# A change to a kernel

A Trainium2 kernel in raw Bass. Each change is traced through the code before it is run; then its result is given, and at the end why.

## The inputs

From the reference program:

~~~python
kernel_name = 'mk_decoder_postln_d4_seqx_r8_6c4b97'
~~~

The reference program's inputs, by name, type and shape:

~~~text
x: float32 [128, 64, 128]
ctx_1024: float32 [128, 64, 128]
itok_Bx1xSx1_0_63: int32 [128, 1, 64, 1]
mask_BxS2_ik0: int32 [128, 64]
L0_attn_wq: float32 [128, 128]
L0_attn_wk: float32 [128, 128]
L0_attn_wv: float32 [128, 128]
L0_attn_wo: float32 [128, 128]
L0_xattn_q_norm_w: float32 [8]
L0_xattn_k_norm_w: float32 [8]
L0_xattn_proj_w: float32 [128, 128]
L0_xattn_proj_b: float32 [128]
L0_ffn_router_weight: float32 [128, 8]
L0_ffn_w1: float32 [8, 128, 352]
L0_ffn_w2: float32 [8, 176, 128]
L1_attn_Wq: float32 [1024, 128]
L1_attn_Wk: float32 [256, 128]
L1_attn_Wv: float32 [256, 128]
L1_attn_Wo: float32 [128, 1024]
L1_xattn_Wq: float32 [128, 128]
L1_xattn_bq: float32 [128]
L1_xattn_Wk: float32 [128, 128]
L1_xattn_bk: float32 [128]
L1_xattn_Wv: float32 [128, 128]
L1_xattn_bv: float32 [128]
L1_xattn_Wo: float32 [128, 128]
L1_xattn_bo: float32 [128]
L1_ffn_in_proj_w: float32 [384, 128]
L1_ffn_in_proj_b: float32 [384]
L1_ffn_out_proj_w: float32 [128, 128]
L1_ffn_out_proj_b: float32 [128]
L1_ffn_ln1_g: float32 [128]
L1_ffn_ln1_b: float32 [128]
L1_ffn_ln2_g: float32 [128]
L1_ffn_ln2_b: float32 [128]
L1_ffn_w_group: float32 [128, 4]
L1_ffn_b_group: float32 [4]
L1_ffn_w_expert: float32 [4, 128, 2]
L1_ffn_b_expert: float32 [4, 2]
L1_ffn_w1: float32 [8, 128, 256]
L1_ffn_b1: float32 [8, 256]
L1_ffn_w2: float32 [8, 256, 128]
L1_ffn_b2: float32 [8, 128]
L2_attn_Wq: float32 [128, 128]
L2_attn_bq: float32 [128]
L2_attn_Wk: float32 [128, 128]
L2_attn_bk: float32 [128]
L2_attn_Wv: float32 [128, 128]
L2_attn_bv: float32 [128]
L2_attn_Wo: float32 [128, 128]
L2_attn_bo: float32 [128]
L2_xattn_Wq: float32 [128, 128]
L2_xattn_bq: float32 [128]
L2_xattn_Wk: float32 [128, 128]
L2_xattn_bk: float32 [128]
L2_xattn_Wv: float32 [128, 128]
L2_xattn_bv: float32 [128]
L2_xattn_Wo: float32 [128, 128]
L2_xattn_bo: float32 [128]
L2_ffn_ln_scale: float32 [128]
L2_ffn_ln_bias: float32 [128]
L2_ffn_attn_w: float32 [128, 128]
L2_ffn_attn_b: float32 [128]
L2_ffn_gate_w: float32 [8, 128]
L2_ffn_w1: float32 [8, 128, 512]
L2_ffn_b1: float32 [8, 512]
L2_ffn_w2: float32 [8, 512, 128]
L2_ffn_b2: float32 [8, 128]
L2_ffn_next_w: float32 [128, 128]
L2_ffn_next_b: float32 [128]
L3_attn_norm1_w: float32 [128]
L3_attn_Wx: float32 [128, 128]
L3_attn_Wy: float32 [128, 128]
L3_attn_conv_w: float32 [4, 128]
L3_attn_conv_b: float32 [128]
L3_attn_Wi: float32 [128, 128]
L3_attn_Wa: float32 [128, 128]
L3_attn_lam: float32 [128]
L3_attn_Wo: float32 [128, 128]
L3_attn_norm2_w: float32 [128]
L3_attn_Wg: float32 [128, 512]
L3_attn_Wu: float32 [128, 512]
L3_attn_Wd: float32 [512, 128]
L3_xattn_ln_q_w: float32 [128]
L3_xattn_ln_q_b: float32 [128]
L3_xattn_w_q: float32 [128, 128]
L3_xattn_b_q: float32 [128]
L3_xattn_ln_k_w: float32 [128]
L3_xattn_ln_k_b: float32 [128]
L3_xattn_w_k: float32 [128, 128]
L3_xattn_b_k: float32 [128]
L3_xattn_ln_v_w: float32 [128]
L3_xattn_ln_v_b: float32 [128]
L3_xattn_w_v: float32 [128, 128]
L3_xattn_b_v: float32 [128]
L3_xattn_ln_o_w: float32 [128]
L3_xattn_ln_o_b: float32 [128]
L3_xattn_w_o: float32 [128, 128]
L3_xattn_b_o: float32 [128]
L3_ffn_W_r: float32 [128, 128]
L3_ffn_W_k: float32 [128, 128]
L3_ffn_W_v: float32 [128, 128]
L3_ffn_mu_r: float32 [128]
L3_ffn_mu_k: float32 [128]
~~~

## The kernel

This version passes the check below. Parts that the changes do not touch are left out, as marked.

~~~python
from contextlib import ExitStack
import numpy as np
import concourse.bass as bass
from concourse import mybir
NB, SEQ, D = 128, 64, 128
HEADS, HD = 16, 8
P = 128
TOK = NB * SEQ
TILES = TOK // P
PAIRS = TILES // 2
BATCH = 512
NBATCH = TOK // BATCH
KVH, GD = 4, 64
HP, HQ = HEADS // 2, HEADS // 4
# ... lines 15 to 22 left out
SQ = ["I", "IQ", "SWAP", "L0q", "L0qs", "L0k", "L0ks", "L0v", "L0o", "L0xo",
# ... lines 24 to 34 left out
        self.sem, self.base = ctx.enter_context(nc.semaphore(name)), 0
# ... lines 36 to 48 left out
def pace(eng, S):
    eng.sem_inc(S["paced"].sem, 1)
# ... lines 51 to 54 left out
    def sb(self, name, shape, dt=F32):
        if name not in self.held:
            self.held[name] = self.enter_context(self.nc.sbuf_tensor(f"{self.layer}_{name}", shape, dt))
        return self.held[name]
# ... lines 59 to 64 left out
        self.mem, self.total, self.drain = mem, total, drain
# ... lines 66 to 68 left out
        self.ok = i is not None or 0 <= c < PAIRS
# ... lines 70 to 79 left out
        self.ok = i is not None or 0 <= c < n
# ... lines 81 to 99 left out
def all_pairs(eng, stages):
    begin, first, ahead = -4, 6, 4
    for n, (slot, drain) in enumerate(stages):
# ... lines 103 to 110 left out
        for c in range(28, PAIRS + drain):
# ... lines 112 to 118 left out
def build(nc, io, out):
    ctx = ExitStack()
    with ctx:
        S = Signals(ctx, nc)
        def sb(name, shape, dt=F32):
            return ctx.enter_context(nc.sbuf_tensor(name, shape, dt))
# ... lines 125 to 127 left out
        W = sb("W", [P, len(SQ), D])
        col = sb("col", [P, len(COL)])
        row = sb("row", [P, len(ROW), D])
# ... lines 131 to 133 left out
        idb = sb("idb", [P, P], BF16)
# ... lines 135 to 137 left out
        maskk = sb("maskk", [P, TILES, SEQ], BF16)
# ... lines 139 to 142 left out
        rowx = sb("rowx", [P, 2, D])
# ... lines 144 to 151 left out
        ident = W[:, SQ.index("I"), :]
# ... lines 153 to 183 left out
        S.advance(dict(zeroed=1))
        def attention(L, q, k, v, o, qs=None, ks=None, bq=None, bqs=None, bk=None, bks=None, bo=None,
                      cq=0, ck=0, cross=False, norm=None, mask=None, ln_o=False, affine=None, keep=None, tally=False, arrive=False, tables=None, follows=None):
            mem = Memory(nc, L) if follows is None else follows.mem
            done_there = {} if follows is None else follows.total
            by_rows = tables is not None
            turned = ks is not None
            turn_c = cross and norm is not None and not by_rows
# ... lines 192 to 202 stand in the diff
            QK = mem.sb("QK", [P, 2, 2, 2 * P])
            KT, QT = QK[:, :, 0, :], QK[:, :, 1, :]
            VS = mem.sb("VS", [P, 2, 4, D]) if by_rows else None
            PR = mem.sb("PR", [P, 2, 4, 2 * HQ, SEQ])
            PT = mem.sb("PT", [P, 2, HP, P])
# ... lines 208 to 210 left out
            OT = mem.sb("OT", [P, 2, 2 * P])
# ... lines 212 to 218 left out
            psS = mem.pb("psS", [P, 4, 2 * HQ, SEQ])
            psP = mem.pb("psP", [P, 2, 4, P])
            psF = mem.pb("psF", [P, 512])
            psB = mem.pb("psB", [P, 512])
            psOT, psJ = psP[:, 0, 0:2, :], psP[:, 1, 0:2, :]
# ... lines 224 to 227 left out
            e = 2 if ln_o else 0
            zero = zeros[:, 0:1]
            GROUPS = ((0, 0, 1), (0, 1, 0), (1, 0, 1), (1, 1, 0))
            def base(name):
                return S[name].base + done_there.get(name, 0)
            def made(eng, name, n):
                if after(n) or done_there.get(name, 0) + n > 0:
# ... lines 235 to 241 stand in the diff
                    return
                eng.wait_ge(S[name].sem, base(name) + (K.h + 1) * each)
            def parity_sem(name, K):
                return S[f"{name}{K.u}"].sem
            def rows_of(K):
                return X[:, bass.ds(K.t, 2), :]
# ... lines 248 to 253 left out
            def count(given, when=True):
                for name, n in given.items():
                    if when:
                        stage.total[name] = stage.total.get(name, 0) + n
            def sync(sp):
                def slot(T):
# ... lines 260 to 263 left out
                    K, N, R_ = T + 2, T + 3, T + 4
                    if (turn_c or tally or by_rows) and R_.ok:
# ... lines 266 to 270 left out
                        sp.dma_start(CS[:, R_.u, :, :], io["ctx"][bass.ds(R_.p * 256, 256), :].rearrange("(t p) d -> p t d", p=P)).then_inc(parity_sem("rows_in", R_), 16)
                    if by_rows and N.ok:
                        made(sp, "o_v", N.p - 1)
                        for a in range(2):
                            pace(sp, S)
                            sp.dma_start(VS[64 * a:64 * a + 64, N.u, :, :], io["ctx"][bass.ds(N.p * 256, 256), :].rearrange("(s k) d -> k s d", s=4)).then_inc(parity_sem("ctx_in", N), 16)
                    if raw and N.ok:
                        made(sp, "f_k", N.p - 1)
                        pace(sp, S)
                        sp.dma_start(CR[:, N.u, :], io["ctxT"][:, bass.ds(N.p * 256, 256)]).then_inc(parity_sem("ctx_in", N), 16)
                    if raw and K.ok:
                        made(sp, "f_v", K.p - 1)
                        pace(sp, S)
                        sp.dma_start(CV[:, K.u, :], io["ctxT"][:, bass.ds(K.p * 256, 256)]).then_inc(parity_sem("side_in", K), 16)
                    if K.ok:
                        made(sp, "k_roped" if turned else "o_k", K.p + 1)
                        pace(sp, S)
# ... lines 288 to 293 stand in the diff
                if arrive:
                    sp.dma_start(W[:, FIRST_W:, :], io["W"][:, FIRST_W:, :]).then_inc(S["weights_rest"].sem, 16)
                    sp.dma_start(row[:, :, :], io["row"].partition_broadcast(P)).then_inc(S["weights_rest"].sem, 16)
                    sp.dma_start(angles[:, :, :], io["angles"]).then_inc(S["weights_rest"].sem, 16)
                    sp.wait_ge(S["weights_rest"].sem, S["weights_rest"].base + 48)
            def rope_product(eng, n, tab):
                parts = RK[:, n].rearrange("p (c s k) -> p c s k", c=2, s=4)
                return eng.tensor_tensor(parts, parts, rope[:, tab:tab + 2, :].unsqueeze(2).to_broadcast([P, 2, 4, SEQ]), ALU.mult)
            def gpsimd(g):
                def rope_rows(N):
# ... lines 304 to 306 left out
                    parity_wait(g, "rows_in", N, 16)
# ... lines 308 to 337 left out
                def slot(T):
# ... lines 339 to 346 left out
                    if F.ok:
# ... lines 348 to 352 left out
                        if not rows_on_dve:
                            nc.gpsimd.tensor_tensor(RB[:, F.u], RB[:, F.u], mv[:, F.u, :, 0:1].to_broadcast([P, 2, D]), ALU.subtract).then_inc(S["mix"].sem, 1)
# ... lines 355 to 357 left out
                            nc.gpsimd.tensor_tensor(rows_of(F), RB[:, F.u], rs[:, F.u, 1, :].unsqueeze(2).to_broadcast([P, 2, D]), ALU.mult).then_inc(S["out_rows"].sem, 1)
                    A = T - 2
                    if ln_o and A.ok:
                        made(g, "normed", A.p + 1)
                        nc.gpsimd.tensor_tensor(ON[:, A.u], ON[:, A.u], rowx[:, 1, :].unsqueeze(1).to_broadcast([P, 2, D]), ALU.add).then_inc(S["o_sum"].sem, 1)
# ... lines 363 to 367 left out
                    J = T - 2 - e
                    if J.ok and bias_row is not None:
                        made(g, "res", J.p - 1)
                        nc.gpsimd.tensor_tensor(XR[:, J.u], rows_of(J), bias_row.unsqueeze(1).to_broadcast([P, 2, D]), ALU.add).then_inc(S["xres"].sem, 1)
                    if N.ok and by_rows:
                        rope_rows(N)
# ... lines 374 to 380 stand in the diff
                            nc.gpsimd.tensor_tensor(CN[:, N.u], CN[:, N.u], stat2[:, bass.ds(N.t, 2), 1:2].to_broadcast([P, 2, D]), ALU.mult).then_inc(S["ctx_normed"].sem, 1)
                        made(g, "f_tx", N.p - 1)
                        if norm == "ln":
                            nc.gpsimd.tensor_tensor(XS[:, N.u], rows_of(N), stat[:, bass.ds(N.t, 2), 1:2].to_broadcast([P, 2, D]), ALU.mult).then_inc(S["xs"].sem, 1)
                        else:
# ... lines 386 to 391 stand in the diff
                        pace(g, S)
                        nc.gpsimd.tensor_tensor(rows_of(U), rows_of(U), affine[0].unsqueeze(1).to_broadcast([P, 2, D]), ALU.mult).then_inc(S["scaled"].sem, 1)
                        made(g, "scaled", U.p + 1)
                        pace(g, S)
                        nc.gpsimd.tensor_tensor(rows_of(U), rows_of(U), affine[1].unsqueeze(1).to_broadcast([P, 2, D]), ALU.add)
                    if tally and N.ok:
                        parity_wait(g, "rows_in", N, 16)
                        mean_squares(N.p, CS[:, N.u], 0, MC[:, N.u, :], "stat_root", "means")
                    M = T + 2
                    if turned and M.ok:
# ... lines 402 to 405 left out
                        parity_wait(g, "keys_in", M - 2, 16 * HQ)
                        nc.gpsimd.tensor_tensor(KT[:, M.u], RK[:, 0, 0:256], RK[:, 0, 256:512], ALU.add).then_inc(S["k_roped"].sem, 1)
# ... lines 408 to 411 left out
                        nc.gpsimd.tensor_tensor(QT[:, M.u], RK[:, 1, 0:256], RK[:, 1, 256:512], ALU.add).then_inc(S["q_roped"].sem, 1)
                    Y = T - 4
                    if tally and Y.ok:
                        made(g, "out_rows", Y.p + 1)
                        mean_squares(Y.p, rows_of(Y), 1, MS[:, Y.u, :], "stat2_root", "means2")
                    yield
                return slot
            def tensor(pe):
# ... lines 420 to 425 stand in the diff
                    if mask is per_tile:
# ... lines 427 to 432 stand in the diff
                                for r in range(4):
                                    nc.tensor.matmul(psS[64 * s:64 * s + 64, r], pick[quarter(r), n, :], causal2[quarter(r), n, :].unsqueeze(1).to_broadcast([32, 2 * HQ, SEQ]),
                                                     start=n == 0, stop=False, skip_group_check=True)
                    for j in range(2):
                        for s in range(2):
                            q4 = 2 * j + s
                            for r in range(4):
                                m = nc.tensor.matmul(psS[64 * s:64 * s + 64, r, j * HQ:(j + 1) * HQ, :], QT[quarter(r), T.u, q4 * SEQ:(q4 + 1) * SEQ], KB[quarter(r), T.u, :, q4, :],
                                                     start=mask is None, stop=True, skip_group_check=True)
                    m.then_inc(S["scores"].sem, 1)
                def fill_turn(M):
                    made(pe, "o_v", M.p - 1)
                    if follows is None and M.i is None and M.p == 1:
                        made(pe, "o_q", 1)
# ... lines 447 to 458 stand in the diff
                    made(pe, "ctx_normed", N.p + 1)
                    made(pe, "o_k", N.p)
                    for n, rows in enumerate((CN, XS)):
                        for a in range(2):
                            m = nc.tensor.transpose(psF[:, (2 * n + a) * P:(2 * n + a + 1) * P], rows[:, N.u, a, :], ident)
                    m.then_inc(S["f_k"].sem, 1)
                def fill_projection(N, s_, w, ws, done):
                    m = nc.tensor.matmul(psF[:, 0:256], w, s_[:, N.u, :], start=True, stop=True)
# ... lines 467 to 469 left out
                def fill_v(M):
                    made(pe, "o_q", reached(M, M.p + 2, PAIRS))
                    if raw:
                        parity_wait(pe, "side_in", M, 16)
# ... lines 474 to 478 left out
                    m.then_inc(S["f_v"].sem, 1)
# ... lines 480 to 485 left out
                def slot(T):
                    A, N, H = T - 1, T + 2, T - 2 - e
# ... lines 488 to 507 left out
                    if N.ok and not by_rows:
                        made(pe, "o_tx", N.p + 1)
                        if raw:
                            parity_wait(pe, "ctx_in", N, 16)
# ... lines 512 to 519 left out
                    if N.ok and not by_rows:
                        made(pe, "o_k", N.p + 1)
                        fill_projection(N, XT, q, qs, "f_q")
                    yield
                    if A.ok:
                        made(pe, "pt_a", 4 * A.p + 2)
                        turn_probs(A, 3)
                    yield
                    if H.ok:
                        made(pe, "ot", H.p + 1)
# ... lines 530 to 537 stand in the diff
                        made(pe, "o_v", A.p + 1)
                        made(pe, "normed", A.p)
                        for j in range(2):
                            made(pe, "pt_a", 4 * A.p + 2 * j + 2)
                            for b in range(HP):
                                for s in range(2):
# ... lines 544 to 547 left out
                    M = T + 1
# ... lines 549 to 552 left out
            def scalar(act):
                def copy_probs(A, g_):
                    j, hb, bank = GROUPS[g_]
                    made(act, "turned", 4 * A.p + g_ + 1)
                    nc.scalar.activation(PT[:, j, 4 * hb:4 * hb + 4, :], psP[:, bank], ACT.Copy).then_inc(S["pt_a"].sem, 1)
                def raw_parts(n, biases):
                    if biases[0] is None:
                        return nc.scalar.activation(RK[:, n, :], psF[:, :], ACT.Copy)
                    nc.scalar.activation(RK[:, n, 0:256], psF[:, 0:256], ACT.Identity, bias=biases[0])
                    return nc.scalar.activation(RK[:, n, 256:512], psF[:, 256:512], ACT.Identity, bias=biases[1])
                def slot(T):
                    A, N, H = T - 1, T + 2, T - 2 - e
                    if H.ok:
                        made(act, "o_turned", H.p + 1)
                        made(act, "proj", H.p - 1)
# ... lines 568 to 580 stand in the diff
                        copy_probs(A, 0)
                    yield
                    if N.ok:
                        made(act, "f_k", N.p + 1)
                        if by_rows:
                            made(act, "scores", N.p - 1)
                            parity_wait(act, "keys_in", N - 2, 16 * HQ)
                            nc.scalar.activation(QK[:, N.u].rearrange("p c t -> p (c t)"), psF[:, :], ACT.Copy).then_inc(S["o_k"].sem, 1)
# ... lines 589 to 591 left out
                        else:
                            parity_wait(act, "keys_in", N - 2, 16 * HQ)
                            nc.scalar.activation(KT[:, N.u, :], psF[:, 0:256], ACT.Identity, bias=bk if bk is not None else zero).then_inc(S["o_k"].sem, 1)
# ... lines 595 to 599 left out
                    if N.ok and not by_rows:
# ... lines 601 to 604 left out
                        else:
                            made(act, "scores", N.p - 1)
                            nc.scalar.activation(QT[:, N.u, :], psF[:, 0:256], ACT.Identity, bias=bq if bq is not None else zero).then_inc(S["o_q"].sem, 1)
# ... lines 608 to 615 left out
                    M = T + 1
                    if M.ok:
                        if by_rows:
                            parity_wait(act, "ctx_in", M, 32)
# ... lines 620 to 631 left out
            def vector(dv):
                def slot(T):
                    if T.ok:
# ... lines 635 to 639 left out
                        nc.vector.tensor_tensor(PR[:, T.u].rearrange("p r h k -> p (r h) k"), sc, mx[:, T.u, :].unsqueeze(2).to_broadcast([P, 2 * HEADS, SEQ]), ALU.subtract).then_inc(S["shifted"].sem, 1)
                    yield
                    M = T + 2
# ... lines 643 to 662 left out
                    if J.ok:
# ... lines 664 to 668 left out
                        nc.vector.tensor_tensor(RB[:, J.u], psJ, XR[:, J.u] if bias_row is not None else rows_of(J), ALU.add).then_inc(S["res"].sem, 1)
# ... lines 670 to 697 left out
                    if A.ok:
                        made(dv, "recip", A.p + 1)
                        made(dv, "o_ready" if ln_o else "o_turned", A.p - 1)
                        nc.vector.tensor_tensor(ON[:, A.u].rearrange("p j (b h d) -> p (j b) h d", h=2, d=HD), o3[:, :, 0:2 * HD].rearrange("p x (h d) -> p x h d", h=2),
                                                rden[:, A.u].unsqueeze(3).to_broadcast([P, 2 * HP, 2, HD]), ALU.mult).then_inc(S["normed"].sem, 1)
                    for V_, mean, st, tallied, rooted in ((T + 2, MC, stat2, "means", "stat_root"), (T - 5, MS, stat, "means2", "stat2_root")):
                        if tally and V_.ok:
                            made(dv, tallied, V_.p + 1)
                            pace(dv, S)
                            nc.vector.reciprocal(st[:, bass.ds(V_.t, 2), :].rearrange("p t h -> p (t h)"), mean[:, V_.u, :]).then_inc(S[rooted].sem, 1)
                    yield
                return slot
            count(dict.fromkeys(("xs", "rstd", "var_eps", "out_rows", "f_k", "o_k", "o_v", "scores", "shifted", "maxed", "probs", "normed",
                                 "recip", "ot", "o_turned", "proj", "res", "bn", "stats"), PAIRS))
            count(dict(turned=4 * PAIRS, pt_a=4 * PAIRS, pv=2 * PAIRS, keys_in0=8 * HQ * PAIRS, keys_in1=8 * HQ * PAIRS))
# ... lines 713 to 722 stand in the diff
            count(dict.fromkeys(("o_sum", "o_bn", "o_stats", "o_eps", "o_rstd", "o_ready"), PAIRS), ln_o)
            stage.sync, stage.gpsimd, stage.tensor, stage.scalar, stage.vector, stage.last = sync, gpsimd, tensor, scalar, vector, last
            return stage
        def run(*stages):
            stages[0].leads = len(stages) > 1
# ... lines 728 to 774 left out
        def batches(eng, slot, depth, ahead=0):
            first = 2
# ... lines 777 to 784 left out
        def routed_experts(L, top, weights, router, bias=None, XO=None, later=None):
            gated, NE, GT = top == 2, 8, 16
            HERE = NBATCH - LATER // TB if later is not None else NBATCH
            PARTS = (16, 32, 16) if gated else (32, 16, 16)
# ... lines 789 to 796 left out
            NB_ = [(top * n * P - NE) // BATCH + NE for n in PARTS]
            first = [sum(NB_[:p]) for p in range(len(PARTS) + 1)]
# ... lines 799 to 835 left out
            XT, SG, G = mem.sb("XT", [P, 2, BATCH]), mem.sb("SG", [P, 2, BATCH]) if gated else None, mem.sb("G", [P, 2, 2, BATCH])
# ... lines 837 to 852 left out
            def made(eng, name, n):
                if n > 0:
                    eng.wait_ge(S[name].sem, S[name].base + n)
# ... lines 856 to 862 left out
            with nc.Block() as block:
                @block.sync
                def _(sp):
# ... lines 866 to 888 left out
                    def expert(J):
# ... lines 890 to 892 left out
                        sp.dma_start(WB[:, J % 4, :], io[weights][bass.ds(which, P), :]).then_inc(S[WEIGHTS_IN[J % 4]].sem, 16)
# ... lines 894 to 916 left out
                def _(g):
# ... lines 918 to 932 left out
                    for p in parts:
# ... lines 934 to 939 left out
                        for b in range(lo, hi):
                            made(g, "mix", b - 3)
                            for t in range(b * TB, (b + 1) * TB):
                                for k in range(top):
                                    nc.gpsimd.indirect_dma_start(out=YG[:, b % 4, k, t % TB, :], out_offset=None, in_=sorted_y[p][:, :],
                                                                 in_offset=bass.IndirectOffsetOnAxis(ap=IDY[:, k, t:t + 1], axis=0)).then_inc(S[GATHERED[b % 4]].sem, 16)
# ... lines 946 to 950 left out
                def _(pe):
# ... lines 952 to 990 left out
                    def first_products(J):
# ... lines 992 to 995 left out
                        if gated:
                            made(pe, "silu", 2 * (J - 1) + 1)
                            nc.tensor.matmul(psH[:, 0, :], WB[:, J % 4, 0:P], XT[:, J % 2, :], start=True, stop=True).then_inc(S["hidden"].sem, 1)
                            made(pe, "g_ready", 2 * (J - 1) + 1)
                            nc.tensor.matmul(psH[:, 1, :], WB[:, J % 4, P:2 * P], XT[:, J % 2, :], start=True, stop=True).then_inc(S["hidden2"].sem, 1)
                            made(pe, "g_ready", 2 * J)
                            nc.tensor.matmul(psH[0:112, 2, :], WB[:, J % 4, 2 * P:2 * P + 112], XT[:, J % 2, :], start=True, stop=True).then_inc(S["hidden"].sem, 1)
                        else:
                            for c in range(2):
                                made(pe, "g_ready", 2 * (J - 1) + c + 1)
                                nc.tensor.matmul(psH[:, c, :], WB[:, J % 4, c * P:(c + 1) * P], XT[:, J % 2, :], start=True, stop=True).then_inc(S["hidden"].sem, 1)
# ... lines 1007 to 1022 left out
                def _(act):
                    for b in range(NBATCH):
                        made(act, "turned", b + 1)
                        made(act, "logits", b - 1)
                        nc.scalar.activation(XT[:, b % 2, :], psX[:, b % 2, :], ACT.Copy).then_inc(S["xt_out"].sem, 1)
# ... lines 1028 to 1031 left out
                    def rows(J):
# ... lines 1033 to 1036 left out
                        nc.scalar.activation(XT[:, J % 2, :], psX[:, J % 2, :], ACT.Copy).then_inc(S["xt_out"].sem, 1)
                    def out_and_store(J):
                        if OUT_ON_ACT:
                            made(act, "expert", J + 1)
                            made(act, STORED[J % 3], 16 * (J // 3))
                            nc.scalar.activation(YB[:, J % 3], psO[:, J % 2], ACT.Copy).then_inc(S["expert_out"].sem, 1)
                        made(act, "expert_out", J + 1)
                        nc.scalar.dma_start(rows_at(sorted_y[part_of[J]], (J - first[part_of[J]]) * BATCH), YB[:, J % 3]).then_inc(S[STORED[J % 3]].sem, 16)
# ... lines 1045 to 1083 left out
                def _(dv):
# ... lines 1085 to 1224 left out
                    def side_work(b):
# ... lines 1226 to 1236 left out
                        nc.vector.tensor_copy(stat2[:, tiles, 0:2], cag[:, :, :]).then_inc(S["side_made"].sem, 1)
# ... lines 1238 to 1352 left out
            def made(self, eng, name, n):
                if n > 0:
                    eng.wait_ge(S[name].sem, S[name].base + n)
# ... lines 1356 to 1445 left out
        def deep_micros(eng, slot, ahead=1):
            first, turns = 4, 5
# ... lines 1448 to 1455 left out
        def expert_blocks():
            FC = 4
# ... lines 1458 to 1460 left out
            XS, XN = mem.sb("XS", [P, 2, TB, D]), mem.sb("XN", [P, 2, TB, D])
            XT, XNT, XA = mem.sb("XT", [P, 2, BATCH]), mem.sb("XNT", [P, 2, BATCH]), mem.sb("XA", [P, 2, BATCH])
            H = mem.sb("H", [P, 2, FC, BATCH])
# ... lines 1464 to 1469 left out
            psF, psB = mem.pb("psF", [P, BATCH]), mem.pb("psB", [P, BATCH])
            psH = mem.pb("psH", [P, 2, BATCH])
            def made(eng, name, n):
                if after(n):
                    eng.wait_ge(S[name].sem, S[name].base + n)
            def mask_in(B):
                return S["side_in1"] if B.u else S["side_in0"]
            with nc.Block() as block:
# ... lines 1478 to 1485 left out
                            got = (S["w_in0"] if B.u == 0 else S["w_in1"]).sem
# ... lines 1487 to 1496 left out
                def _(g):
                    def slot(B):
                        N, E = B + 1, B - 2
# ... lines 1500 to 1511 left out
                def _(pe):
                    def slot(B):
                        A, E = B - 1, B - 2
# ... lines 1515 to 1571 left out
                def _(dv):
                    def slot(B):
                        A, E, G_, N = B - 1, B - 2, B - 3, B + 1
# ... lines 1575 to 1620 left out
                            nc.vector.scalar_tensor_tensor(maskk[:, A.rows, :], KEEP[:, :, :], NEG, causal[:, :].unsqueeze(1).to_broadcast([P, TB, SEQ]), ALU.mult, ALU.add).then_inc(S["side_made"].sem, 1)
# ... lines 1622 to 1626 left out
        def channel_mix():
            mem = Memory(nc, "L3f")
            NSEQ = BATCH // SEQ
            XS = mem.sb("XS", [P, 2, TB, D])
# ... lines 1631 to 1639 left out
            def made(eng, name, n):
                if after(n):
                    eng.wait_ge(S[name].sem, S[name].base + n)
# ... lines 1643 to 1653 left out
            with nc.Block() as block:
                @block.gpsimd
                def _(g):
                    def slot(B):
                        A, E, M = B - 1, B - 2, B + 2
                        if M.ok:
                            made(g, "turned", M.b - 1)
                            nc.gpsimd.tensor_copy(XS[:, M.u], X[:, M.rows, :]).then_inc(S["xs"].sem, 1)
# ... lines 1662 to 1697 left out
                def _(act):
                    def slot(B):
                        N = B + 1
                        if N.ok:
# ... lines 1702 to 1704 left out
                            nc.scalar.activation(XP[:, N.u, :, 1:SEQ], seqs(psT[:, N.u, :])[:, :, 0:SEQ - 1], ACT.Copy).then_inc(S["xt_out"].sem, 1)
# ... lines 1706 to 1717 left out
                def _(dv):
                    def slot(B):
                        A, E, G_ = B - 1, B - 2, B - 3
# ... lines 1721 to 1734 left out
        def recurrent_block():
            FC, CK = 4, 4
# ... lines 1737 to 1744 left out
            XN, UN = mem.sb("XN", [P, 2, TB, D]), mem.sb("UN", [P, 2, TB, D])
            XT, UT = mem.sb("XT", [P, 2, BATCH]), mem.sb("UT", [P, 2, BATCH])
# ... lines 1747 to 1762 left out
            def made(eng, name, n):
                if after(n):
                    eng.wait_ge(S[name].sem, S[name].base + n)
# ... lines 1766 to 1817 left out
            with nc.Block() as block:
                @block.gpsimd
                def _(g):
# ... lines 1821 to 1825 left out
                    def slot(B):
                        N, R_, A, E = B + 1, B - 1, B - 2, B - 3
# ... lines 1828 to 1834 left out
                        if N.ok:
# ... lines 1836 to 1842 left out
                            nc.gpsimd.tensor_tensor(XN[:, N.u], X[:, N.rows, :], ms[:, N.u, 0, :].unsqueeze(2).to_broadcast([P, TB, D]), ALU.mult).then_inc(S["xn"].sem, 1)
# ... lines 1844 to 1854 left out
                def _(pe):
# ... lines 1856 to 1861 left out
                    def slot(B):
                        R_, A, E = B - 1, B - 2, B - 3
                        if B.ok:
# ... lines 1865 to 1871 left out
                            nc.tensor.matmul(psX, Wm("L3Wx"), XT[:, B.u, :], start=True, stop=True).then_inc(S["xb"].sem, 1)
# ... lines 1873 to 1891 left out
                        if B.ok:
                            made(pe, "gates_out", B.b)
                            nc.tensor.matmul(psY, Wm("L3Wy"), XT[:, B.u, :], start=True, stop=True).then_inc(S["yb"].sem, 1)
# ... lines 1895 to 1912 left out
                def _(act):
# ... lines 1914 to 1917 left out
                    def slot(B):
                        R_, A = B - 1, B - 2
                        if B.ok:
                            made(act, "turned", B.b + 1)
                            nc.scalar.activation(XT[:, B.u, :], psT[:, :], ACT.Copy, scale=nw[:, 0:1]).then_inc(S["xt_out"].sem, 1)
# ... lines 1923 to 1927 left out
                        if A.ok:
                            made(act, "turned2", A.b + 1)
                            made(act, "hidden", FC * (A.b - 1))
                            nc.scalar.activation(UT[:, A.u, :], psT[:, :], ACT.Copy, scale=nw[:, 1:2]).then_inc(S["u_out"].sem, 1)
# ... lines 1932 to 1950 left out
                def _(dv):
# ... lines 1952 to 1968 left out
                    def slot(B):
                        N, R_, A, E, G_ = B + 1, B - 1, B - 2, B - 3, B - 4
                        if A.ok:
                            made(dv, "h_rstd", A.b + 1)
                            made(dv, "turned2", A.b - 1)
                            nc.vector.tensor_tensor(UN[:, A.u], H1[:, A.u], ms2[:, A.u, 0, :].unsqueeze(2).to_broadcast([P, TB, D]), ALU.mult).then_inc(S["un"].sem, 1)
# ... lines 1975 to 2051 left out
        def grouped_attention(later):
            QC = HEADS // 2
# ... lines 2054 to 2056 left out
            XS, XT = mem.sb("XS", [P, 2, 2, D]), mem.sb("XT", [P, 2, 2 * P])
# ... lines 2058 to 2062 left out
            OT = mem.sb("OT", [P, 2, QC, SEQ])
            RB, st, ag, rs = mem.sb("RB", [P, 2, D]), mem.sb("st", [P, 2, 6]), mem.sb("ag", [P, 2, 2]), mem.sb("rs", [P, 2, 2])
            psF, psS = mem.pb("psF", [P, 2, 512]), mem.pb("psS", [P, 2, 8, SEQ])
            psP, psO = mem.pb("psP", [P, 2, 4, P]), mem.pb("psO", [P, 2, 4, P])
            psJ = psO[:, 0, 0, :]
# ... lines 2068 to 2084 left out
            def copy_out(eng, N, n):
# ... lines 2086 to 2091 left out
                elif kind == "q":
                    if after(2 * N.p - 2):
                        eng.wait_ge(S["scores"].sem, S["scores"].base + 2 * N.p - 2)
                    dst, src = QT[:, N.u, 2 * k:2 * k + 2, :].rearrange("p c t -> p (c t)"), bank
                elif kind == "k":
                    if after(2 * N.p - 2):
                        eng.wait_ge(S["scores"].sem, S["scores"].base + 2 * N.p - 2)
# ... lines 2099 to 2103 left out
                if act:
                    nc.scalar.activation(dst, src, ACT.Copy).then_inc(S["out_a"].sem, 1)
# ... lines 2106 to 2113 left out
            with nc.Block() as block:
                @block.gpsimd
                def _(g):
                    def slot(T):
                        N, A = T + 2, T - 2
                        later.all_rows(g, T)
                        if T.par == 0 and N.ok:
                            if after((N.p - 2) * NFILL + 1):
                                g.wait_ge(S["front"].sem, S["front"].base + (N.p - 2) * NFILL + 1)
                            nc.gpsimd.tensor_copy(XS[:, N.u], X[:, bass.ds(N.t, 2), :]).then_inc(S["xs"].sem, 1)
# ... lines 2124 to 2134 left out
                def _(pe):
# ... lines 2136 to 2159 left out
                    def slot(T):
                        A = T - 1
                        if T.ok:
# ... lines 2163 to 2166 left out
                            for r in range(2):
                                half_ = slice(64 * r, 64 * r + 64)
                                mk = causal[half_, :].unsqueeze(1).to_broadcast([64, QC, SEQ])
# ... lines 2170 to 2178 left out
                            m.then_inc(S["scores"].sem, 1)
# ... lines 2180 to 2214 left out
                def _(act):
                    def slot(T):
                        A = T - 1
                        copies(act, T, 0)
                        if A.ok:
# ... lines 2220 to 2222 left out
                            nc.scalar.activation(PT[:, 0:4, :], psP[:, 0], ACT.Copy).then_inc(S["pt_a"].sem, 1)
                            act.wait_ge(S["turned_b"].sem, S["turned_b"].base + A.t + 1)
                            nc.scalar.activation(PT[:, 4:8, :], psP[:, 1], ACT.Copy).then_inc(S["pt_b"].sem, 1)
# ... lines 2226 to 2229 left out
                        if A.ok:
# ... lines 2231 to 2233 left out
                            nc.scalar.activation(OT[:, 0, :, :], psQ[:, 0], ACT.Copy).then_inc(S["ot_a"].sem, 1)
# ... lines 2235 to 2238 left out
                def _(dv):
                    def slot(T):
                        A, E = T - 1, T - 2
                        later.all_rows(dv, T)
                        if T.ok:
                            sc = psS[:, :, :, :].rearrange("p b h k -> p (b h) k")
                            dv.wait_ge(S["scores"].sem, S["scores"].base + T.t + 1)
# ... lines 2246 to 2249 left out
                            nc.vector.tensor_tensor(PR[:, T.par].rearrange("p (c r) k -> p r c k", r=2), psS[:, :, :, :],
                                                    mx[:, T.par, :].rearrange("p (r c) -> p r c", r=2).unsqueeze(3).to_broadcast([P, 2, QC, SEQ]), ALU.subtract).then_inc(S["shifted"].sem, 1)
                        copies(dv, T, 0)
                        copies(dv, T, 1)
                        if A.ok:
# ... lines 2255 to 2257 left out
                            nc.vector.tensor_copy(OT[:, 1, :, :], psQ[:, 1]).then_inc(S["ot_b"].sem, 1)
                        copies(dv, T, 2)
                        if T.ok:
# ... lines 2261 to 2267 left out
                            nc.vector.tensor_tensor(PR[:, T.par], PR[:, T.par], rden[:, T.par, 1, :].unsqueeze(2).to_broadcast([P, HEADS, SEQ]), ALU.mult).then_inc(S["normed"].sem, 1)
# ... lines 2269 to 2272 left out
                        if A.ok:
# ... lines 2274 to 2276 left out
                            nc.vector.tensor_tensor(RB[:, A.par, :], psJ, X[:, bass.ds(A.t, 1), :].rearrange("p a d -> p (a d)"), ALU.add).then_inc(S["res"].sem, 1)
# ... lines 2278 to 2284 left out
            S.advance(dict.fromkeys(("scores", "maxed", "shifted", "probs", "turned_a", "turned_b", "pt_a", "pt_b", "pv", "normed",
                                     "ot_a", "ot_b", "proj", "res", "bn", "stats", "var_eps", "rstd", "out_rows", "summed", "recip"), TILES))
            S.advance(dict(grouped_in=96))
            S.advance(dict.fromkeys(("own", "mix", "in_bn", "in_stats", "in_eps", "in_rstd", "late_shift", "late_rows"), LATER))
            S.advance({f"gathered{n}": 32 * len(range(n, LATER, 4)) for n in range(4)})
# ... lines 2290 to 2295 stand in the diff
        run(attention("L0x", None, None, None, Wm("L0xo"), bo=R("L0xb"), cross=True, norm="rms", tables=turn_rows))
        rest = Memory(nc, "rest")
        later = LateRows(rest)
        routed_experts("L0f", 2, "w12a", "rwa", later=later)
        grouped_attention(later)
        rest.close()
# ... lines 2302 to 2308 stand in the diff
        keep.close()
        turning = attention("L2a", Wm("L2q"), Wm("L2k"), Wm("L2v"), Wm("L2o"), qs=Wm("L2qs"), ks=Wm("L2ks"), bq=C("L2bq"), bqs=C("L2bqs"),
                  bk=C("L2bk"), bks=C("L2bks"), bo=rowb[:, 2, :], cq=2, ck=2, mask=static)
        run(turning, attention("L2x", Wm("L2xq"), Wm("L2xk"), Wm("L2xv"), Wm("L2xo"), bq=C("L2xbq"), bk=C("L2xbk"), bo=rowb[:, 3, :], cross=True, follows=turning))
        expert_blocks()
        recurrent_block()
# ... lines 2315 to 2348 left out
    T = lambda n: a[n].T
# ... lines 2350 to 2423 left out
~~~

## The check

Each version is built for the chip and then run in the instruction-level simulator with its race detector on. The run must end, and the outputs must be finite and agree with the reference within bounds. A version can fail by a data race, a semaphore race, a deadlock, NaN or inf, wrong values, a read of memory that it has not written, or a refusal by the build. The simulator fills memory that was never written with NaN and refuses most reads of bytes that still belong to an earlier tile.

## Change 1, to the kernel above

~~~diff
--- before.py
+++ after.py
@@ -192,11 +192,13 @@
             raw = cross and not turn_c and not by_rows
             products_on_dve = tally or ln_o
             rows_on_dve = True
+            MQ = mem.sb("MQ", [P, 2, 2, SEQ], BF16) if mask is by_key else None
             XS = mem.sb("XS", [P, 2, 2, D])
             CS, CN = (mem.sb(n, [P, 2, 2, D]) for n in ("CS", "CN")) if turn_c or tally or by_rows else (None, None)
             XR = mem.sb("XR", [P, 2, 2, D])
-            XT = mem.sb("XT", [P, 2, 2 * P])
-            CT = mem.sb("CT", [P, 2, 2 * P]) if turn_c else None
+            CX = mem.sb("CX", [P, 2, 2, 2 * P]) if turn_c else None
+            XT = CX[:, :, 1, :] if turn_c else mem.sb("XT", [P, 2, 2 * P])
+            CT = CX[:, :, 0, :] if turn_c else None
             CR, CV = (mem.sb(n, [P, 2, 2 * P]) for n in ("CR", "CV")) if raw else (None, None)
             RA = mem.sb("RA", [P, 2, 2, 2 * P]) if by_rows else None
             RK = mem.sb("RK", [P, 2, 512]) if turned else None
@@ -235,7 +237,8 @@
                     eng.wait_ge(S[name].sem, base(name) + n)
             src = (CR if raw else CT) if cross else XT
             srcv = (CV if raw else CT) if cross else XT
-            bias_row = rowx[:, 0, :] if ln_o else bo
+            bias_on_pe = by_rows
+            bias_row = rowx[:, 0, :] if ln_o else None if bias_on_pe else bo
             def parity_wait(eng, name, K, each):
                 name = f"{name}{K.u}"
                 if K.i is None and K.c < 0 and name not in done_there:
@@ -288,6 +291,11 @@
                         made(sp, "scores", K.p - 1)
                         for b in range(HQ):
                             sp.dma_start(KB[b:P:HQ, K.u, b, :, :].rearrange("p s k -> p (s k)"), KT[b:P:HQ, K.u, :]).then_inc(parity_sem("keys_in", K), 16)
+                    if mask is by_key and K.ok:
+                        made(sp, "side_made", 1)
+                        pace(sp, S)
+                        for r in range(4):
+                            sp.dma_start(MQ[32 * r:32 * r + 2, K.u], maskk[0:P:SEQ, bass.ds(K.t, 2), :]).then_inc(parity_sem("w_in", K), 16)
                     yield
                 return slot
             def last(sp):
@@ -374,7 +382,7 @@
                     if N.ok and not by_rows:
                         if turn_c:
                             parity_wait(g, "rows_in", N, 16)
-                            made(g, "f_tc", N.p - 1)
+                            made(g, "f_tx", N.p - 1)
                             pace(g, S)
                             nc.gpsimd.tensor_tensor(CN[:, N.u], CS[:, N.u], stat2[:, bass.ds(N.t, 2), 0:1].to_broadcast([P, 2, D]), ALU.subtract).then_inc(S["ctx_centred"].sem, 1)
                             made(g, "ctx_centred", N.p + 1)
@@ -386,6 +394,8 @@
                             nc.gpsimd.tensor_copy(XS[:, N.u], rows_of(N)).then_inc(S["xs"].sem, 1)
                         if keep is not None:
                             nc.gpsimd.tensor_tensor(keep[0][:, bass.ds(N.t, 2), :], rows_of(N), keep[1].unsqueeze(1).to_broadcast([P, 2, D]), ALU.add)
+                    if mask is by_key and T.i is None and T.c == -4:
+                        nc.gpsimd.memset(MQ[:, :, :, :], 0.0).then_inc(S["side_made"].sem, 1)
                     U = T - 4
                     if U.ok and affine is not None:
                         made(g, "out_rows", U.p + 1)
@@ -420,6 +430,8 @@
                 def scores(T):
                     made(pe, "q_roped" if turned else "o_k" if by_rows else "o_q", T.p + 1)
                     parity_wait(pe, "keys_in", T, 16 * HQ)
+                    if mask is by_key:
+                        parity_wait(pe, "w_in", T, 64)
                     made(pe, "shifted", T.p)
                     quarter = lambda r: slice(32 * r, 32 * r + 32)
                     pace(pe, S)
@@ -427,6 +439,13 @@
                         mk = mask(T).unsqueeze(2).to_broadcast([P, 2, HQ, SEQ])
                         for r in range(4):
                             nc.tensor.matmul(psS[:, r].rearrange("p (j b) k -> p j b k", j=2), idb[:, :], mk, start=True, stop=False, skip_group_check=True)
+                    if mask is by_key:
+                        mk = MQ[:, T.u].unsqueeze(2).to_broadcast([P, 2, HQ, SEQ])
+                        for s in range(2):
+                            for r in range(4):
+                                nc.tensor.matmul(psS[64 * s:64 * s + 64, r].rearrange("p (j b) k -> p j b k", j=2),
+                                                 idb[quarter(r), 32 * r + s:32 * r + s + 1].to_broadcast([32, SEQ]), mk[quarter(r)],
+                                                 start=True, stop=False, skip_group_check=True)
                     if mask is static:
                         for n in range(2):
                             for s in range(2):
@@ -447,12 +466,11 @@
                     if turn_c:
                         made(pe, "ctx_normed", M.p + 1)
                         for a in range(2):
-                            m = nc.tensor.transpose(psF[:, a * P:a * P + P], CN[:, M.u, a, :], ident)
-                        m.then_inc(S["f_tc"].sem, 1)
-                        made(pe, "o_tc", M.p + 1)
+                            nc.tensor.transpose(psF[:, a * P:a * P + P], CN[:, M.u, a, :], ident)
                     made(pe, "xs", M.p + 1)
+                    side = 2 if turn_c else 0
                     for a in range(2):
-                        m = nc.tensor.transpose(psF[:, a * P:a * P + P], XS[:, M.u, a, :], ident)
+                        m = nc.tensor.transpose(psF[:, (side + a) * P:(side + a + 1) * P], XS[:, M.u, a, :], ident)
                     m.then_inc(S["f_tx"].sem, 1)
                 def fill_rows(N):
                     made(pe, "xs", N.p + 1)
@@ -530,8 +548,10 @@
                         made(pe, "pt_a", reached(T, 4 * T.p - 1, 4 * PAIRS))
                         if not A.ok:
                             made(pe, "res", H.p)
+                        if bias_on_pe:
+                            nc.tensor.matmul(psJ, ident, bo.unsqueeze(1).to_broadcast([P, 2, D]), start=True, stop=False, skip_group_check=True)
                         for a in range(2):
-                            m = nc.tensor.matmul(psJ[:, a, :], OT[:, H.u, a * P:a * P + P], o, start=True, stop=True)
+                            m = nc.tensor.matmul(psJ[:, a, :], OT[:, H.u, a * P:a * P + P], o, start=not bias_on_pe, stop=True, skip_group_check=bias_on_pe)
                         m.then_inc(S["proj"].sem, 1)
                     yield
                     if A.ok:
@@ -568,13 +588,12 @@
                         nc.scalar.activation(OT[:, H.u, :], flat(psOT), ACT.Copy).then_inc(S["ot"].sem, 1)
                     yield
                     if N.ok and not by_rows:
+                        made(act, "f_tx", N.p + 1)
+                        made(act, "f_q" if raw else "f_v", N.p - 1)
                         if turn_c:
-                            made(act, "f_tc", N.p + 1)
-                            made(act, "f_v", N.p - 1)
-                            nc.scalar.activation(CT[:, N.u, :], psF[:, 0:256], ACT.Copy).then_inc(S["o_tc"].sem, 1)
-                        made(act, "f_tx", N.p + 1)
-                        made(act, "f_q" if cross else "f_v", N.p - 1)
-                        nc.scalar.activation(XT[:, N.u, :], psF[:, 0:256], ACT.Copy).then_inc(S["o_tx"].sem, 1)
+                            nc.scalar.activation(CX[:, N.u].rearrange("p c t -> p (c t)"), psF[:, :], ACT.Copy).then_inc(S["o_tx"].sem, 1)
+                        else:
+                            nc.scalar.activation(XT[:, N.u, :], psF[:, 0:256], ACT.Copy).then_inc(S["o_tx"].sem, 1)
                     yield
                     if A.ok:
                         made(act, "pv", 2 * A.p)
@@ -713,10 +732,11 @@
             count(dict.fromkeys(("f_tx", "f_q", "f_v", "o_tx", "o_q"), PAIRS), not by_rows)
             count(dict(rope_parts=4 * PAIRS, rope_sums=2 * PAIRS, ctx_normed=PAIRS, rows_in0=8 * PAIRS, rows_in1=8 * PAIRS, ctx_in0=16 * PAIRS, ctx_in1=16 * PAIRS), by_rows)
             count(dict.fromkeys(("q_roped", "k_roped", "gates_out", "gates"), PAIRS), turned)
+            count(dict(side_made=1, w_in0=32 * PAIRS, w_in1=32 * PAIRS), mask is by_key)
             count(dict(xres=PAIRS), bias_row is not None)
             count(dict(mix=PAIRS), not rows_on_dve)
             count(dict(ctx_in0=8 * PAIRS, ctx_in1=8 * PAIRS, side_in0=8 * PAIRS, side_in1=8 * PAIRS), raw)
-            count(dict(rows_in0=8 * PAIRS, rows_in1=8 * PAIRS, ctx_centred=PAIRS, ctx_normed=PAIRS, f_tc=PAIRS, o_tc=PAIRS), turn_c)
+            count(dict(rows_in0=8 * PAIRS, rows_in1=8 * PAIRS, ctx_centred=PAIRS, ctx_normed=PAIRS), turn_c)
             count(dict(scaled=PAIRS), affine is not None)
             count(dict(rows_rest=16 * MORE, weights_rest=48), arrive)
             count(dict(rows_in0=8 * PAIRS, rows_in1=8 * PAIRS, squares=4 * PAIRS, squares2=4 * PAIRS, means=PAIRS, means2=PAIRS, stat_root=PAIRS, stat2_root=PAIRS), tally)
@@ -2290,6 +2310,7 @@
             S.advance(dict(front=NFILL * PAIRS, out_a=NA * PAIRS, out_d=ND * PAIRS, xs=PAIRS))
             mem.close()
         static = lambda T: causal[:, :]
+        by_key = lambda T: maskk[:, bass.ds(T.t, 2), :]
         per_tile = lambda T: maskk[:, bass.ds(T.t, 2), :]
         run(attention("L0a", Wm("L0q"), Wm("L0k"), Wm("L0v"), Wm("L0o"), qs=Wm("L0qs"), ks=Wm("L0ks"), mask=static, tally=True, arrive=True))
         head_roots()
@@ -2302,7 +2323,7 @@
         keep = Memory(nc, "keep")
         XO = keep.sb("XO", [P, TILES, D])
         masked = attention("L1x", Wm("L1xq"), Wm("L1xk"), Wm("L1xv"), Wm("L1xo"), bq=C("L1bq"), bk=C("L1bk"), bo=rowb[:, 0, :],
-                  cross=True, mask=per_tile)
+                  cross=True, mask=by_key)
         run(masked, attention("L1f", Wm("L1fq"), Wm("L1fk"), Wm("L1fv"), Wm("L1fo"), bq=C("L1fbq"), bk=C("L1fbk"), bo=rowb[:, 1, :],
                   affine=(R("g1"), R("b1")), keep=(XO, R("b2")), follows=masked))
         routed_experts("L1m", 1, "w12b", "rwb", "rbb", XO)
~~~

### Trace

Step 1. The hunks, in order.
- Allocation: `MQ` is [P, 2, 2, 64] bf16, 512 bytes per partition, only for `by_key`. `CT` and `XT` become halves of `CX` under `turn_c`.
- `bias_on_pe = by_rows` makes `bias_row` None there.
- sync: four DMAs per pair from `maskk` rows 0 and 64 into `MQ[32r:32r+2, K.u]`, on `w_in0`/`w_in1`.
- gpsimd: the `f_tc` wait becomes `f_tx`, and a one-time `MQ` memset increments `side_made`.
- PE `scores`: a `w_in` wait of 64 per pair and eight mask matmuls into `psS`.
- PE `fill_turn`: `f_tc`/`o_tc` go, and context and rows share `psF`.
- PE projection: a bias matmul into `psJ`, then accumulation.
- ACT: one copy into `CX`, or the old `XT` copy.
- Counts: `side_made`, `w_in0`, `w_in1` are added; `f_tc`, `o_tc` are removed.
- `by_key` is defined and L1x uses it.

Step 2. Which calls take `turn_c`? It needs `cross`, a norm and not `by_rows`. Among the printed calls, L0x has a norm but passes `tables`, while L1x and L2x have no norm. None takes it. For the other stages `side` is 0, so the transposes write `psF[:, a*P:...]` as before. The ACT wait `"f_q" if raw else "f_v"` equals the old `"f_q" if cross` for L1x and L2x (raw) and the old `f_v` for L0a, L1f, L2a. The `XT` copy is unchanged.

Step 3. Would the `turn_c` path be consistent all the same? `fill_turn` waits for `ctx_normed` and `xs`, writes context to columns 0-255 and rows to 256-511, and increments `f_tx` once. One 512-column copy fills `CX[:, u]` with CT then XT, matching the new views. `f_v` N.p-1 protects the older parity as long as `f_v` is the last of the readers; the order of the fills stands in lines left out. No printed call depends on it.

Step 4. The mask arithmetic. `lhsT` is `idb[quarter(r), 32r+s]` repeated over 64 columns, so it is 1 on partition 32r+s and 0 on the other 31. The moving operand is `MQ[quarter(r), T.u]`, broadcast over four b. The output at partitions 64s to 64s+63 is `MQ[32r+s, u, j, k]`. The DMA puts `maskk` partition 0 on 32r and partition 64 on 32r+1, so the value is `maskk[64s, t+j, k]`. The old form gave `maskk[64s+q, t+j, k]`. They agree if the mask does not depend on the query q. L1x is cross-attention and its mask is a key padding mask by the name; the lines that fill `maskk` before L1x are left out. The visible `maskk` write with `causal` is in `expert_blocks`, which runs after L1x, so causality does not enter here from that line. This remains a residual risk.

Step 5. Does the contraction over 32 partitions read unwritten bytes? Only two partitions per quarter are written by DMA. The other 30 come from `nc.gpsimd.memset(MQ[:, :, :, :], 0.0)`, which covers all 128 partitions and both parities. Without it, the matmuls would read unwritten bytes. The memset is guarded by `T.c == -4`, and `begin, first, ahead = -4, 6, 4` starts there; sync's `R_ = T + 4` needs that first trip too. It is outside the `N.ok` block, and at `T.c == -4` no earlier wait of that slot belongs to a valid pair.

Step 6. Order of memset, DMA and PE. sync runs `made(sp, "side_made", 1)` before each group, at base+1, met by the single increment. The DMA completions raise `w_in`, which PE awaits, so PE is behind the memset through that chain. No wait cycle: gpsimd memsets at slot -4, sync first needs it at slot -2 for pair 0.

Step 7. `w_in` by hand. Pair 0: four DMAs of 16 on `w_in0`, 64; PE waits (0+1)*64. Pair 1 is the same on `w_in1`. Pair 2 on `w_in0` reaches 128, waited as 2*64. Last, pair 31 is h=15 on `w_in1`: 1024. The count is 32*PAIRS = 32*32 = 1024. Can pair 2's increments fill pair 0's wait, or overwrite `MQ[:, 0]` early? sync has already executed `made(sp, "scores", K.p - 1)`, which for K=2 is scores ≥ 1, so pair 0's scores are complete, and these had waited for 64. For pair 31 it is scores ≥ 30, covering pair 29. Both hazards are closed by that line.

Step 8. PSUM banks of `psS`: 8*64 fp32 is 2 KiB, so r names the bank. Row tile r writes only bank r, in mask and score matmuls alike, so the Trainium skill's PSUM page warning about two row tiles in one bank is not touched. Each start=True clears bank r in the two quadrants of s only; then scores come with `start=mask is None`, False, and add on set bits. `made(pe, "shifted", T.p)` frees the banks before. Shapes [64, 2, 4, 64] match with 512 columns; both operands are bf16 and start on the same quadrant. The stationary step is 0, and no rule in the Trainium skill forbids it.

Step 9. DMA legality: two source partitions 64 apart through dim 0, as `KT[b:P:HQ]` also steps dim 0. The source run is two tiles of 64 bf16 inside one row. The free offset `bass.ds(K.t, 2)` is an index inside `maskk`.

Step 10. Bias on PE for L0x. `ident.T @ bo` gives the broadcast row on each partition, twice. `psJ` is [P, 2, 128] within bank 1 of `psP`. The bias matmul sits after the same `ot`, `pt_a` and `res` waits that protected the first projection matmul. Its start=True clears the bank once; the two projections have start False at disjoint columns and add. No other PE instruction intervenes. `row` was loaded in L0a's `last`, which waits for +48, before this stage.

Step 11. Who replaces `XR`? `bias_row` None removes the gpsimd add and the `xres` count together, and vector reads `rows_of(J)`. That form already serves L0a, where `bo` is None. Lines 664 to 668 are left out, so whether the `xres` wait is conditional is not printed, but L0a has no `xres` increment and needs it to be. `out_rows` for J follows from `res` of J, so X is read before it is overwritten. The bias is counted once.

Step 12. Names and space. `by_key` is assigned before the first `run(attention(...))`, like `static`. L1f passes no mask and never touches `MQ`. Growth is 512 bytes; the total cannot be formed. `w_in0`, `w_in1` and `side_made` are existing signals.

Step 13. Weighing. No ordering or start-flag fault is found. The riskiest access is PE's read of `MQ` over whole quarters, closed by the memset with `made(sp, "side_made", 1)`, and its reuse, closed by `made(sp, "scores", K.p - 1)`. What remains is the query independence of `maskk` and the space. A pass is expected.

Verdict before the run: it passes the check (chance of passing: 82 in 100).

### Result

The version passed the check. It also gave the right result on a Trainium2 chip.

## Why change 1 passed

A near version failed with a data race:

~~~text
PsumBankConflict: PSUM bank conflict (core 0): PE WRITE(L1x_psS) and the earlier PE WRITE(L1x_psS) both use PSUM bank 2, partitions 0-31, and nothing orders them: the earlier instruction is PE instruction #11480 and engine PE is only synchronized with PE instructions through #11467. PSUM collision: two Tensor Engine matmuls from different row tiles (stationary operands at SBUF partitions 0 and 64, tiling mode 32x64) write the same PSUM bank quadrant (partitions 0-63 and 0-63) without ordering. The PE array runs different row tiles of one tiling mode concurrently; on trn2 this is NRT error 1004 (PSUM_COLLISION) at 4 or more fp32 columns per matmul and silently wrong sums at 1-2 columns.
[cut]
~~~

From that version to this one:

~~~diff
--- before.py
+++ after.py
@@ -292,4 +292,9 @@
                         for b in range(HQ):
                             sp.dma_start(KB[b:P:HQ, K.u, b, :, :].rearrange("p s k -> p (s k)"), KT[b:P:HQ, K.u, :]).then_inc(parity_sem("keys_in", K), 16)
+                    if mask is by_key and K.ok:
+                        made(sp, "side_made", 1)
+                        pace(sp, S)
+                        for r in range(4):
+                            sp.dma_start(MQ[32 * r:32 * r + 2, K.u], maskk[0:P:SEQ, bass.ds(K.t, 2), :]).then_inc(parity_sem("w_in", K), 16)
                     yield
                 return slot
@@ -390,9 +395,6 @@
                         if keep is not None:
                             nc.gpsimd.tensor_tensor(keep[0][:, bass.ds(N.t, 2), :], rows_of(N), keep[1].unsqueeze(1).to_broadcast([P, 2, D]), ALU.add)
-                    E = T + 1
-                    if mask is by_key and E.ok:
-                        made(g, "scores", E.p - 1)
-                        pace(g, S)
-                        nc.gpsimd.tensor_copy(MQ[:, E.u], mask(E)).then_inc(S["side_made"].sem, 1)
+                    if mask is by_key and T.i is None and T.c == -4:
+                        nc.gpsimd.memset(MQ[:, :, :, :], 0.0).then_inc(S["side_made"].sem, 1)
                     U = T - 4
                     if U.ok and affine is not None:
@@ -429,4 +431,6 @@
                     made(pe, "q_roped" if turned else "o_k" if by_rows else "o_q", T.p + 1)
                     parity_wait(pe, "keys_in", T, 16 * HQ)
+                    if mask is by_key:
+                        parity_wait(pe, "w_in", T, 64)
                     made(pe, "shifted", T.p)
                     quarter = lambda r: slice(32 * r, 32 * r + 32)
@@ -437,12 +441,10 @@
                             nc.tensor.matmul(psS[:, r].rearrange("p (j b) k -> p j b k", j=2), idb[:, :], mk, start=True, stop=False, skip_group_check=True)
                     if mask is by_key:
-                        made(pe, "side_made", T.p + 1)
-                        pace(pe, S)
                         mk = MQ[:, T.u].unsqueeze(2).to_broadcast([P, 2, HQ, SEQ])
-                        for r in range(4):
-                            for s in range(2):
-                                first = 32 * (2 * s + r % 2)
-                                nc.tensor.matmul(psS[64 * s:64 * s + 64, r].rearrange("p (j b) k -> p j b k", j=2), idb[first:first + 32, first:first + 1].to_broadcast([32, SEQ]),
-                                                 mk[first:first + 32], start=True, stop=False, skip_group_check=True)
+                        for s in range(2):
+                            for r in range(4):
+                                nc.tensor.matmul(psS[64 * s:64 * s + 64, r].rearrange("p (j b) k -> p j b k", j=2),
+                                                 idb[quarter(r), 32 * r + s:32 * r + s + 1].to_broadcast([32, SEQ]), mk[quarter(r)],
+                                                 start=True, stop=False, skip_group_check=True)
                     if mask is static:
                         for n in range(2):
@@ -731,5 +733,5 @@
             count(dict(rope_parts=4 * PAIRS, rope_sums=2 * PAIRS, ctx_normed=PAIRS, rows_in0=8 * PAIRS, rows_in1=8 * PAIRS, ctx_in0=16 * PAIRS, ctx_in1=16 * PAIRS), by_rows)
             count(dict.fromkeys(("q_roped", "k_roped", "gates_out", "gates"), PAIRS), turned)
-            count(dict(side_made=PAIRS), mask is by_key)
+            count(dict(side_made=1, w_in0=32 * PAIRS, w_in1=32 * PAIRS), mask is by_key)
             count(dict(xres=PAIRS), bias_row is not None)
             count(dict(mix=PAIRS), not rows_on_dve)
~~~

The easiest place to break is `psS`, where mask and score matmuls accumulate into the same bank and quadrants. For each r, the scores read `QT[quarter(r), ...]` into `psS[64 * s:64 * s + 64, r, ...]`. The mask now reads `idb[quarter(r), ...]` and `mk[quarter(r)]` into the same bank r, so each bank sees a single row tile.

The near version used `first = 32 * (2 * s + r % 2)`. With r=2, s=0 that gives 0, while the scores for r=2 start at 64. Both write partitions 0-63 of one bank. The message reports stationary operands at 0 and 64, `L1x_psS`, bank 2, mode 32x64. The pair is likely this mask matmul and a score matmul; instruction #11480 is not tied to a printed line.

The deciding rule, in the message and the PSUM skill page, is that two row tiles of one tiling mode may not write one bank and quadrant unordered.

Serving all four quarters needs the mask rows on other partitions, so DMAs fill two rows per quarter. The memset zeroes the other 30, and `made(sp, "side_made", 1)` orders it first. `parity_wait(pe, "w_in", T, 64)` holds the reader, and `made(sp, "scores", K.p - 1)` protects reuse.

The trace in hindsight. Step 8 decided it: "Row tile r writes only bank r" is exactly what the near version broke, though step 13 ranks the `MQ` read as riskier. The recounts hold: 30 other partitions, 64 per pair, 32*PAIRS = 1024 per parity, and scores ≥ 1 before pair 2. Step 4 rested on the left-out fill of `maskk`, and step 11 on left-out lines about the `xres` wait. The pass settles for the simulator the query independence, that wait, space and the step-0 stationary operand; the right result on the chip supports the same for the inputs run there. The `turn_c` path of step 3 is taken by no printed call, so it is not run as far as the print shows.

To carry over. When a mask or bias matmul is added to a PSUM accumulation made by quarter-array matmuls, compute the stationary operand's start partition and the tiling mode for every writer of each bank and quadrant: unordered writers of one tiling mode must share one row tile.
